# A change to a kernel

A Trainium2 kernel in raw Bass. Each change is traced through the code before it is run; then its result is given, and at the end why.

## The inputs

From the reference program:

~~~python
kernel_name = 'mk_adj_preln_d1_adj_r2_351932'
_drawn_inputs = setup_inputs
def setup_inputs(seed: int=0):
    np.random.seed(seed)
    _w = jnp.asarray
    def _rec_inputs():
        import jax
        import jax.numpy as jnp
        _gk = jax.random.key(seed)
        x = 0.0001732 + 1 * jax.random.normal(jax.random.fold_in(_gk, 1), (5120, 64), jnp.float32)
        _w = (1.0 + jnp.arange(5120, dtype=jnp.float32)) ** (-0.5)
        _w = _w / _w.mean()
        _pij = jnp.clip(0.00078125 * _w[:, None] * _w[None, :], 0.0, 1.0)
        _a = jax.random.uniform(jax.random.fold_in(_gk, 2), (5120, 5120)) < _pij
        _af = _a.astype(jnp.float32)
        _af = _af * jax.random.uniform(jax.random.fold_in(_gk, 3), (5120, 5120), jnp.float32, 0.05, 0.02)
        adj = _af
        return (x, adj)
    x, adj = _rec_inputs()
    def _L0_gnn_setup():
        import jax, jax.numpy as jnp
        import numpy as np
        N_USERS = 2048
        N_ITEMS = 3072
        EMB = 64
        LN_EPS = 1e-05
        key = jax.random.key(seed)
        ks = jax.random.split(key, 10)
        N = N_USERS + N_ITEMS
        ego = jax.random.normal(ks[0], (N, EMB), jnp.float32)
        adj = (jax.random.uniform(ks[1], (N, N), jnp.float32) < 0.01).astype(jnp.float32) * 0.02
        xav = float(np.sqrt(6.0 / (EMB + EMB)))
        W_u = jax.random.uniform(ks[2], (EMB, EMB), jnp.float32, -xav, xav)
        W_i = jax.random.uniform(ks[3], (EMB, EMB), jnp.float32, -xav, xav)
        diag_u = jax.random.uniform(ks[4], (N_USERS,), jnp.float32, 0.99, 1.01)
        diag_i = jax.random.uniform(ks[5], (N_ITEMS,), jnp.float32, 0.99, 1.01)
        par_u = jax.random.uniform(ks[6], (2,), jnp.float32, 0.0, 0.99)
        par_i = jax.random.uniform(ks[7], (2,), jnp.float32, 0.0, 0.99)
        ln_gamma = jnp.ones((EMB,), jnp.float32)
        ln_beta = jnp.zeros((EMB,), jnp.float32)
        return {'ego_embeddings': ego, 'adj': adj, 'W_u': W_u, 'diag_u': diag_u, 'par_u': par_u, 'W_i': W_i, 'diag_i': diag_i, 'par_i': par_i, 'ln_gamma': ln_gamma, 'ln_beta': ln_beta}
    _L0_gnn_all = _L0_gnn_setup()
    _L0_gnn_in = {k: v for k, v in _L0_gnn_all.items() if k in ('W_u', 'diag_u', 'par_u', 'W_i', 'diag_i', 'par_i', 'ln_gamma', 'ln_beta')}
    del _L0_gnn_all
    return {'x': x, 'adj': adj, 'L0_gnn_W_u': _L0_gnn_in['W_u'], 'L0_gnn_diag_u': _L0_gnn_in['diag_u'], 'L0_gnn_par_u': _L0_gnn_in['par_u'], 'L0_gnn_W_i': _L0_gnn_in['W_i'], 'L0_gnn_diag_i': _L0_gnn_in['diag_i'], 'L0_gnn_par_i': _L0_gnn_in['par_i'], 'L0_gnn_ln_gamma': _L0_gnn_in['ln_gamma'], 'L0_gnn_ln_beta': _L0_gnn_in['ln_beta']}
def setup_inputs(seed=0):
    import zlib
    import numpy as np
    out = dict(_drawn_inputs(seed))
    spreads = {'L0_gnn_ln_gamma': (1.0, 0.2), 'L0_gnn_ln_beta': (0.0, 0.1)}
    factors = {'L0_gnn_diag_u': 8.0, 'L0_gnn_W_i': 2.924, 'L0_gnn_diag_i': 8.0}
    for name, (base, spread) in spreads.items():
        noise = np.random.default_rng([zlib.crc32(name.encode()), seed]).standard_normal(out[name].shape)
        drawn = base * np.exp(spread * noise) if base else spread * noise
        out[name] = jnp.asarray(drawn.astype(out[name].dtype))
    for name, factor in factors.items():
        out[name] = (out[name] * factor).astype(out[name].dtype)
    return out
~~~

## The kernel

This version passes the check below. Lines that stand in the diff are not repeated here, as marked.

~~~python
from contextlib import ExitStack
# ... lines 2 to 22 stand in the diff
ACT = mybir.ActivationFunctionType
AX = mybir.AxisListType
def gnn_layer(nc, x, adj_rows, adj_cols, adj_last, w_u, w_i, diag, par_u, par_i, gamma, beta, out):
    ctx = ExitStack()
    with ctx:
        def sb(name, shape):
# ... lines 29 to 37 stand in the diff
        centre = sb("centre", [P, P])
        wdiag = sb("wdiag", [P, 2, P])
        diag_s = sb("diag_s", [P, TILES])
        par = sb("par", [P, 2, 2])
        gamma_s = sb("gamma_s", [P, D])
        beta_s = sb("beta_s", [P, D])
        eps = sb("eps", [P, 1])
        centred = sb("centred", [P, 2, GT, D])
        squares = sb("squares", [P, 2, GT, D])
        scaled = sb("scaled", [P, 2, GT, D])
        mean = sb("mean", [P, 2, GT])
        var = sb("var", [P, 2, GT])
# ... lines 50 to 67 stand in the diff
        s_centre_part = sem("s_centre_part")
        s_centre = sem("s_centre")
        s_sum = sem("s_sum")
        s_mean = sem("s_mean")
        s_centred = sem("s_centred")
        s_squares = sem("s_squares")
        s_var = sem("s_var")
        s_std = sem("s_std")
        s_rstd = sem("s_rstd")
        s_scale = sem("s_scale")
        s_h = sem("s_h")
        s_dh = sem("s_dh")
        s_dh_across = sem("s_dh_across")
        s_dh_copied = sem("s_dh_copied")
        s_dhw = sem("s_dhw")
        s_dhw_copied = sem("s_dhw_copied")
        s_dhw_back = sem("s_dhw_back")
        s_e = sem("s_e")
        s_res_part = sem("s_res_part")
        s_res = sem("s_res")
        s_first_done = sem("s_first_done")
# ... lines 89 to 96 stand in the diff
        s_o_gamma = sem("s_o_gamma")
        s_o_scaled = sem("s_o_scaled")
        s_o_done = sem("s_o_done")
        s_out = sem("s_out")
        def middle_steps(eng, step):
# ... lines 102 to 119 stand in the diff
            sp.dma_start(xs[:, 0:GT, :], x[:, 0:GT, :]).then_inc(s_x[0], 16)
            sp.dma_start(diag_s[:], diag).then_inc(s_diag, 16)
            for n, v in enumerate((par_u, par_i)):
# ... lines 123 to 149 stand in the diff
            sp.wait_ge(s_out, 16 * GROUPS)
        @block.gpsimd
        def _(pool):
            nc.gpsimd.memset(eps[:], LN_EPS).then_inc(s_eps, 1)
            nc.gpsimd.memset(ident[:], 0.0).then_inc(s_zero, 1)
            nc.gpsimd.memset(wdiag[:], 0.0).then_inc(s_zero, 1)
            nc.gpsimd.memset(zeros[:], 0.0).then_inc(s_zero, 1)
            nc.gpsimd.memset(centre[:], 0.0).then_inc(s_zero, 1)
            pool.wait_ge(s_zero, 4)
            nc.gpsimd.affine_select(out=ident[:], in_=ident[:], compare_op=ALU.not_equal, fill=1.0, base=0,
                                    pattern=[[-1, P]], channel_multiplier=1).then_inc(s_ident, 1)
            for m in range(GROUPS):
                if m == 0:
                    pool.wait_ge(s_scale, 2)
                if m >= 2:
                    pool.wait_ge(s_dh_across, m - 1)
                pool.wait_ge(s_h, m + 1)
                nc.gpsimd.tensor_tensor(scaled[:, m % 2], e[:, rows_of(m), :], by_tile(diag_s[:, rows_of(m)]),
                                        ALU.mult).then_inc(s_dh, 1)
                nc.gpsimd.tensor_tensor(xs[:, rows_of(m), :], xs[:, rows_of(m), :], e[:, rows_of(m), :],
                                        ALU.add).then_inc(s_res_part, 1)
            pool.wait_ge(s_vectors, 32)
            for m in range(GROUPS):
                pool.wait_ge(s_res_part, m + 1)
                nc.gpsimd.tensor_tensor(xs[:, rows_of(m), :], xs[:, rows_of(m), :],
                                        beta_s[:].unsqueeze(1).to_broadcast([P, GT, D]),
                                        ALU.add).then_inc(s_res, 1)
            pool.wait_ge(s_res, GROUPS)
            for d in range(2):
                half = slice(D * d, D * (d + 1))
                nc.gpsimd.memset(centre[half, half], -1.0 / D).then_inc(s_centre_part, 1)
# ... lines 181 to 190 stand in the diff
                    act.dma_start(wdiag[D * d:D * (d + 1), n, D * d:D * (d + 1)], w).then_inc(s_w, 16)
            act.dma_start(gamma_s[:], gamma.partition_broadcast(P)).then_inc(s_vectors, 16)
            act.dma_start(beta_s[:], beta.partition_broadcast(P)).then_inc(s_vectors, 16)
            def square(n):
                act.wait_ge(s_centred, n + 1)
                if n >= 2:
                    act.wait_ge(s_var, n - 1)
                nc.scalar.activation(squares[:, n % 2], centred[:, n % 2], ACT.Square).then_inc(s_squares, 1)
            def square_out(m):
                n = GROUPS + m
                act.wait_ge(s_o_centred, m + 1)
                act.wait_ge(s_var, n - 1)
                nc.scalar.activation(squares[:, n % 2], turn[:, m % 2].rearrange("p (k d) -> p k d", d=D),
                                     ACT.Square).then_inc(s_squares, 1)
            def std(n):
                act.wait_ge(s_var, n + 1)
                if n == 0:
                    act.wait_ge(s_eps, 1)
                nc.scalar.activation(var[:, n % 2], var[:, n % 2], ACT.Sqrt, bias=eps[:],
                                     scale=1.0 / D).then_inc(s_std, 1)
            def dh_across(m):
                act.wait_ge(s_dh_across, m + 1)
                if m >= 2:
                    act.wait_ge(s_dhw_back, m - 1)
                nc.scalar.copy(across[:, m % 2], h_acc[:, m]).then_inc(s_dh_copied, 1)
# ... lines 216 to 253 stand in the diff
                if m + 2 < GROUPS:
# ... lines 255 to 264 stand in the diff
                act.wait_ge(s_group_done, GROUPS * PANELS + m + 1)
                if m >= 2:
                    act.wait_ge(s_o_centred, m - 1)
                nc.scalar.copy(across[:, m % 2], h_acc[:, m]).then_inc(s_o_across, 1)
                square_out(m)
                std(GROUPS + m)
        @block.vector
        def _(dve):
            def centre_rows(n, source):
                nc.vector.tensor_reduce(mean[:, n % 2], source, AX.X, ALU.add).then_inc(s_sum, 1)
                dve.wait_ge(s_sum, n + 1)
                nc.vector.tensor_scalar(mean[:, n % 2], mean[:, n % 2], 1.0 / D, None, ALU.mult).then_inc(s_mean, 1)
                dve.wait_ge(s_mean, n + 1)
                nc.vector.tensor_tensor(centred[:, n % 2], source, by_tile(mean[:, n % 2]),
                                        ALU.subtract).then_inc(s_centred, 1)
            def sum_squares(n):
                dve.wait_ge(s_squares, n + 1)
                nc.vector.tensor_reduce(var[:, n % 2], squares[:, n % 2], AX.X, ALU.add).then_inc(s_var, 1)
            def inverse_deviation(n):
                dve.wait_ge(s_std, n + 1)
                nc.vector.reciprocal(rstd[:, n % 2], var[:, n % 2]).then_inc(s_rstd, 1)
                dve.wait_ge(s_rstd, n + 1)
                return by_tile(rstd[:, n % 2])
            def centre_x(m):
                dve.wait_ge(s_x[m], 16)
                centre_rows(m, xs[:, rows_of(m), :])
            def layer_input(m):
                sum_squares(m)
                r = inverse_deviation(m)
                nc.vector.scalar_tensor_tensor(e[:, rows_of(m), :], centred[:, m % 2], 0.0, r,
                                               ALU.max, ALU.mult).then_inc(s_h, 1)
            def embed(m):
                dve.wait_ge(s_dhw_back, m + 1)
# ... lines 298 to 320 stand in the diff
                nc.vector.tensor_scalar(diag_s[:, lo:hi], diag_s[:, lo:hi], par[:, n, 0:1], par[:, n, 1:2],
                                        ALU.mult, ALU.mult).then_inc(s_scale, 1)
            for m in range(1, GROUPS + 2):
                if m < GROUPS:
                    centre_x(m)
                if m <= GROUPS:
# ... lines 327 to 333 stand in the diff
            for m in range(GROUPS):
                n = GROUPS + m
                sum_squares(n)
                if m == 0:
                    dve.wait_ge(s_vectors, 32)
                nc.vector.tensor_tensor(scaled[:, m % 2], turn[:, m % 2].rearrange("p (k d) -> p k d", d=D),
                                        gamma_rows, ALU.mult).then_inc(s_o_gamma, 1)
                r = inverse_deviation(n)
                dve.wait_ge(s_o_gamma, m + 1)
                nc.vector.tensor_tensor(scaled[:, m % 2], scaled[:, m % 2], r, ALU.mult).then_inc(s_o_scaled, 1)
                dve.wait_ge(s_o_scaled, m + 1)
                dve.wait_ge(s_res, m + 1)
                res = xs[:, rows_of(m), :].rearrange("p (s b) d -> p b s d", s=2)
                nc.vector.tensor_tensor(res, scaled[:, m % 2].rearrange("p (b s) d -> p b s d", s=2), res,
                                        ALU.add).then_inc(s_o_done, 1)
# ... lines 349 to 356 stand in the diff
                                               scaled[:, m % 2, 2 * b:2 * b + 2, :].rearrange("p k d -> p (k d)"),
                                               ident[:])
                last.then_inc(s_dh_across, 1)
            def dh_weights(m):
                if m == 0:
                    pe.wait_ge(s_w, 64)
                pe.wait_ge(s_dh_copied, m + 1)
                nc.tensor.matmul(h_acc[:, m], wdiag[:, int(m >= USER_GROUPS)], across[:, m % 2],
                                 start=True, stop=True).then_inc(s_dhw, 1)
            def dhw_turn(m):
                pe.wait_ge(s_dhw_copied, m + 1)
                for b in range(BLOCKS):
                    last = nc.tensor.transpose(h_acc[:, m, P * b:P * (b + 1)],
                                               across[:, m % 2, P * b:P * (b + 1)], ident[:])
                last.then_inc(s_dhw_back, 1)
            def clear(m):
# ... lines 373 to 384 stand in the diff
                    last.then_inc(s_first_done, 1)
                return last
            def turn_block(rows, b):
# ... lines 388 to 425 stand in the diff
                for b in range(BLOCKS):
                    last = nc.tensor.transpose(t_acc[:, P * b:P * (b + 1)], t_across[:, P * b:P * (b + 1)], ident[:])
                    if isinstance(g, int) and g == 0 and b == 0:
                        last.then_inc(s_group_done, 1)
                last.then_inc(s_t_back, 1)
# ... lines 431 to 447 stand in the diff
                    pe.wait_ge(s_centre, 1)
                pe.wait_ge(s_o_across, m + 1)
                if m >= 2:
# ... lines 451 to 478 stand in the diff
            for m in range(GROUPS):
                second_waits(LAST, m)
                second(LAST, LAST % 2, m, (0, 1))
                if m >= 1:
                    out_turn(m - 1)
                second(LAST, LAST % 2, m, (2, 3)).then_inc(s_group_done, 1)
            out_turn(GROUPS - 1)
def kernel(x, adj, L0_gnn_W_u, L0_gnn_diag_u, L0_gnn_par_u, L0_gnn_W_i, L0_gnn_diag_i, L0_gnn_par_i,
           L0_gnn_ln_gamma, L0_gnn_ln_beta):
    import concourse.bacc as bacc
    import numpy as np
    from concourse.bass_utils import run_bass_kernel_spmd
# ... lines 491 to 507 stand in the diff
        "par_u": np.asarray(L0_gnn_par_u),
        "par_i": np.asarray(L0_gnn_par_i),
        "gamma": np.asarray(L0_gnn_ln_gamma),
        "beta": np.asarray(L0_gnn_ln_beta),
    }
    nc = bacc.Bacc("TRN2", target_bir_lowering=False, num_devices=1)
    ins = [nc.dram_tensor(name, a.shape, F32, kind="ExternalInput").ap() for name, a in arrays.items()]
    out = nc.dram_tensor("out", (P, TILES, D), F32, kind="ExternalOutput").ap()
    gnn_layer(nc, *ins, out)
    got = run_bass_kernel_spmd(nc, [arrays], core_ids=[0]).results[0]["out"]
    return np.ascontiguousarray(np.swapaxes(got, 0, 1)).reshape(N, D)
~~~

## The check

Each version is built for the chip and then run in the instruction-level simulator with its race detector on. The run must end, and the outputs must be finite and agree with the reference within bounds. A version can fail by a data race, a semaphore race, a deadlock, NaN or inf, wrong values, a read of memory that it has not written, or a refusal by the build. The simulator fills memory that was never written with NaN and refuses most reads of bytes that still belong to an earlier tile.

## Change 1, to the kernel above

~~~diff
--- before.py
+++ after.py
@@ -2,21 +2,26 @@
 import concourse.bass as bass
 from concourse import mybir
 P = 128
+Q = 32
 N = 5120
 D = 64
 N_USERS = 2048
 CHUNK = 512
+CHUNKS = N // CHUNK
 PANELS = N // CHUNK
+LAST = PANELS - 1
 BLOCKS = CHUNK // P
-GROUPS = N // (2 * CHUNK)
+GROUPS = CHUNKS // 2
 GT = 2 * BLOCKS
 TILES = N // P
 USER_GROUPS = N_USERS // (2 * CHUNK)
-TURNS = GROUPS * BLOCKS // 2
-LAST = PANELS - 1
-LAST_LOADED = (0, 1, 2, 3, 4)
-LAST_TURNED = [m for m in range(GROUPS) if m not in LAST_LOADED]
 LN_EPS = 1e-5
+TURNED = (0, 4, 8)
+SHIFTED = (2, 5, 6)
+LOADED = tuple(c for c in range(CHUNKS) if c not in TURNED + SHIFTED)
+STRAIGHT = tuple(sorted(SHIFTED + LOADED))
+TURNS = len(TURNED) * BLOCKS // 2
+assert max(TURNED) > max(SHIFTED)
 F32 = mybir.dt.float32
 BF16 = mybir.dt.bfloat16
 ALU = mybir.AluOpType
@@ -29,9 +34,9 @@
             return ctx.enter_context(nc.sbuf_tensor(name, shape, F32))
         def sem(name):
             return ctx.enter_context(nc.semaphore(name))
-        turned = sb("turned", [P, 2, GROUPS, BLOCKS, CHUNK])
-        direct = sb("direct", [P, GROUPS, BLOCKS, CHUNK])
-        cols = sb("cols", [P, GROUPS, BLOCKS, CHUNK])
+        turned = sb("turned", [P, 2, len(TURNED), BLOCKS, CHUNK])
+        direct = sb("direct", [P, len(STRAIGHT), BLOCKS, CHUNK])
+        cols = sb("cols", [P, len(STRAIGHT), BLOCKS, CHUNK])
         xs = sb("xs", [P, TILES, D])
         e = sb("e", [P, TILES, D])
         ident = sb("ident", [P, P])
@@ -50,18 +55,19 @@
         rstd = sb("rstd", [P, 2, GT])
         across = sb("across", [P, 2, CHUNK])
         t_across = sb("t_across", [P, CHUNK])
+        t_parts = sb("t_parts", [P, BLOCKS, 2, D])
         t = sb("t", [P, 2, BLOCKS, D])
         zeros = ctx.enter_context(nc.sbuf_tensor("zeros", [P, CHUNK], BF16))
         h_acc = ctx.enter_context(nc.psum_tensor("h_acc", [P, GROUPS, CHUNK], F32))
         t_acc = ctx.enter_context(nc.psum_tensor("t_acc", [P, CHUNK], F32))
         turn = ctx.enter_context(nc.psum_tensor("turn", [P, 2, CHUNK], F32))
+        s_x = [sem(f"s_x{m}") for m in range(GROUPS)]
         s_diag = sem("s_diag")
         s_vectors = sem("s_vectors")
         s_w = sem("s_w")
-        s_turned = [[sem(f"s_turned{a}{m}") for m in range(GROUPS)] for a in range(2)]
-        s_direct = [sem(f"s_direct{m}") for m in range(GROUPS)]
-        s_cols = [sem(f"s_cols{m}") for m in range(GROUPS)]
-        s_x = s_cols
+        s_turned = [[sem(f"s_turned{a}{i}") for i in range(len(TURNED))] for a in range(2)]
+        s_direct = [sem(f"s_direct{i}") for i in range(len(STRAIGHT))]
+        s_cols = [sem(f"s_cols{i}") for i in range(len(LOADED))]
         s_eps = sem("s_eps")
         s_zero = sem("s_zero")
         s_ident = sem("s_ident")
@@ -89,8 +95,11 @@
         s_group_done = sem("s_group_done")
         s_turn_full = [sem(f"s_turn_full{b}") for b in range(2)]
         s_turn_kept = [sem(f"s_turn_kept{b}") for b in range(2)]
+        s_shift_full = sem("s_shift_full")
+        s_shifted = sem("s_shifted")
         s_t_across = sem("s_t_across")
         s_t_back = sem("s_t_back")
+        s_t_parts = sem("s_t_parts")
         s_t = sem("s_t")
         s_o_across = sem("s_o_across")
         s_o_centred = sem("s_o_centred")
@@ -102,18 +111,30 @@
             with eng.Fori(0, PANELS // 2 - 1) as i:
                 step(2 * i + 1, 1, i)
                 step(2 * i + 2, 0, i + 1)
-        def turned_groups(g):
-            return LAST_TURNED if isinstance(g, int) and g == LAST else list(range(GROUPS))
-        def turns_before(g, m):
-            return TURNS * (g + 1) + BLOCKS // 2 * turned_groups(g).index(m)
-        def turns_before_0(m, chunk):
-            return BLOCKS * m + BLOCKS // 2 * chunk
+        def is_last(g):
+            return isinstance(g, int) and g == LAST
+        def turns(g, c):
+            return c in TURNED and not is_last(g)
+        def turns_before(g, c):
+            return TURNS * g + BLOCKS // 2 * TURNED.index(c)
+        def shifts_before(g, c):
+            return BLOCKS * (len(SHIFTED) * g + SHIFTED.index(c))
         def turned_loads(a, half):
             return half + 2 * a
+        def as_stored(a, c):
+            return turned[:, a, TURNED.index(c)] if c in TURNED else direct[:, STRAIGHT.index(c)]
+        def transposed(g, a, c, b):
+            if c in STRAIGHT:
+                return cols[:, STRAIGHT.index(c), b]
+            if is_last(g):
+                return turned[:, 0, TURNED.index(c), b]
+            return turned[:, a, TURNED.index(c), :, P * b:P * (b + 1)]
+        def bank(b):
+            return turn[:, b % 2].rearrange("p (k r) -> p k r", k=BLOCKS)
         def rows_of(m):
             return slice(GT * m, GT * (m + 1))
-        def by_tile(v, d=D):
-            return v.unsqueeze(2).to_broadcast([P, GT, d])
+        def by_tile(v):
+            return v.unsqueeze(2).to_broadcast([P, GT, D])
         block = ctx.enter_context(nc.Block())
         @block.sync
         def _(sp):
@@ -123,27 +144,33 @@
                 sp.dma_start(par[:, n, :], v.partition_broadcast(P)).then_inc(s_diag, 16)
             def load(where, what, signal):
                 sp.dma_start(where.rearrange("p b c -> p (b c)"), what).then_inc(signal, 16)
-            def load_cols(g, m):
-                load(cols[:, m], adj_cols[g - 1, m], s_cols[m])
+            def load_rows(g, a, c):
+                load(as_stored(a, c), adj_rows[g, c],
+                     s_turned[a][TURNED.index(c)] if c in TURNED else s_direct[STRAIGHT.index(c)])
+            def load_cols(g, c):
+                load(cols[:, STRAIGHT.index(c)], adj_cols[g, LOADED.index(c)], s_cols[LOADED.index(c)])
             def step(g, a):
                 for m in range(GROUPS):
                     sp.wait_ge(s_group_done, GROUPS * (g - 1) + m + 1)
-                    load(turned[:, a, m], adj_rows[g, m, 0], s_turned[a][m])
-                    load(direct[:, m], adj_rows[g, m, 1], s_direct[m])
-                    if not (isinstance(g, int) and g == 1):
-                        load_cols(g - 1, m)
-            for m in range(GROUPS):
-                load(turned[:, 1, m], adj_rows[0, m, 0], s_turned[1][m])
-                load(direct[:, m], adj_rows[0, m, 1], s_direct[m])
+                    for c in (2 * m, 2 * m + 1):
+                        if c in SHIFTED and not (isinstance(g, int) and g == 1):
+                            sp.wait_ge(s_shifted, shifts_before(g - 1, c) + BLOCKS)
+                        load_rows(g, a, c)
+                        if c in LOADED:
+                            load_cols(g - 1, c)
+            for c in range(CHUNKS):
+                load_rows(0, 1, c)
             step(1, 1)
             with sp.Fori(1, PANELS // 2) as i:
                 step(2 * i, 0)
                 step(2 * i + 1, 1)
             for m in range(GROUPS):
                 sp.wait_ge(s_group_done, GROUPS * LAST + m + 1)
-                if m in LAST_LOADED:
-                    load(turned[:, 0, m], adj_last[LAST_LOADED.index(m)], s_turned[0][m])
-                load_cols(LAST, m)
+                for c in (2 * m, 2 * m + 1):
+                    if c in TURNED:
+                        load(turned[:, 0, TURNED.index(c)], adj_last[TURNED.index(c)], s_turned[0][TURNED.index(c)])
+                    if c in LOADED:
+                        load_cols(LAST, c)
             for m in range(GROUPS):
                 sp.wait_ge(s_o_done, m + 1)
                 sp.dma_start(out[:, rows_of(m), :], xs[:, rows_of(m), :]).then_inc(s_out, 16)
@@ -181,10 +208,16 @@
             pool.wait_ge(s_centre_part, 2)
             nc.gpsimd.affine_select(out=centre[:], in_=centre[:], compare_op=ALU.not_equal, fill=1.0 - 1.0 / D,
                                     base=0, pattern=[[-1, P]], channel_multiplier=1).then_inc(s_centre, 1)
+            def add_t(g, a):
+                pool.wait_ge(s_t_parts, g + 1)
+                nc.gpsimd.tensor_tensor(t[:, a], t_parts[:, :, 0], t_parts[:, :, 1], ALU.add).then_inc(s_t, 1)
+            add_t(0, 0)
+            middle_steps(pool, lambda g, a, half: add_t(g, a))
+            add_t(LAST, LAST % 2)
         @block.scalar
         def _(act):
             for m in range(1, GROUPS):
-                act.dma_start(xs[:, GT * m:GT * (m + 1), :], x[:, GT * m:GT * (m + 1), :]).then_inc(s_x[m], 16)
+                act.dma_start(xs[:, rows_of(m), :], x[:, rows_of(m), :]).then_inc(s_x[m], 16)
             act.wait_ge(s_zero, 4)
             for n, w in enumerate((w_u, w_i)):
                 for d in range(2):
@@ -216,38 +249,41 @@
             def dhw_across(m):
                 act.wait_ge(s_dhw, m + 1)
                 nc.scalar.copy(across[:, m % 2], h_acc[:, m]).then_inc(s_dhw_copied, 1)
-            def keep_turn(g, a, m, b):
-                act.wait_ge(s_turn_full[b % 2], turns_before(g, m) + b // 2 + 1)
-                nc.scalar.copy(turned[:, a, m, :, P * b:P * (b + 1)],
-                               turn[:, b % 2].rearrange("p (k r) -> p k r", k=BLOCKS)
-                               ).then_inc(s_turn_kept[b % 2], 1)
+            def keep_turns(g, a, c, blocks):
+                for b in blocks:
+                    act.wait_ge(s_turn_full[b % 2], turns_before(g, c) + b // 2 + 1)
+                    nc.scalar.copy(transposed(g, a, c, b), bank(b)
+                                   ).then_inc(s_turn_kept[b % 2], 1)
             def keep_t_across(g):
                 act.wait_ge(s_first_done, g + 1)
                 nc.scalar.copy(t_across[:], t_acc[:]).then_inc(s_t_across, 1)
+            def keep_t_parts(g):
+                act.wait_ge(s_t_back, g + 1)
+                nc.scalar.copy(t_parts[:].rearrange("p b s d -> p (b s d)"), t_acc[:]).then_inc(s_t_parts, 1)
             def step(g, a, half):
                 for m in range(GROUPS):
+                    chunks = [c for c in (2 * m, 2 * m + 1) if turns(g, c)]
                     if m == GROUPS - 1:
                         keep_t_across(g)
-                    if m in turned_groups(g):
-                        for b in range(1, BLOCKS, 2):
-                            keep_turn(g, a, m, b)
-            def keep_turn_0(m, chunk, blocks):
-                for b in blocks:
-                    act.wait_ge(s_turn_full[b % 2], turns_before_0(m, chunk) + b // 2 + 1)
-                    where = (turned[:, 0, m, :, P * b:P * (b + 1)],
-                             cols[:, m, b].rearrange("p (k r) -> p k r", k=BLOCKS))[chunk]
-                    nc.scalar.copy(where, turn[:, b % 2].rearrange("p (k r) -> p k r", k=BLOCKS)
-                                   ).then_inc(s_turn_kept[b % 2], 1)
+                    for c in chunks:
+                        keep_turns(g, a, c, (0, 1))
+                    if m == GROUPS - 1:
+                        keep_t_parts(g)
+                    for c in chunks:
+                        keep_turns(g, a, c, (2, 3))
+            def keep_turns_0(m, blocks):
+                for c in (2 * m, 2 * m + 1):
+                    if c in TURNED:
+                        keep_turns(0, 0, c, blocks)
             square(0)
             square(1)
             std(0)
-            keep_turn_0(0, 0, range(2))
+            keep_turns_0(0, (0, 1))
             dh_across(0)
             square(2)
             std(1)
-            keep_turn_0(0, 0, range(2, BLOCKS))
+            keep_turns_0(0, (2, 3))
             dhw_across(0)
-            keep_turn_0(0, 1, range(BLOCKS))
             for m in range(GROUPS):
                 if m + 3 < GROUPS:
                     square(m + 3)
@@ -255,10 +291,10 @@
                     std(m + 2)
                 if m + 1 < GROUPS:
                     dh_across(m + 1)
-                    keep_turn_0(m + 1, 0, range(BLOCKS))
                     dhw_across(m + 1)
-                    keep_turn_0(m + 1, 1, range(BLOCKS))
+                    keep_turns_0(m + 1, range(BLOCKS))
             keep_t_across(0)
+            keep_t_parts(0)
             middle_steps(act, step)
             step(LAST, LAST % 2, LAST // 2)
             for m in range(GROUPS):
@@ -298,23 +334,27 @@
                 dve.wait_ge(s_res_part, m + 1)
                 nc.vector.tensor_tensor(e[:, rows_of(m), :], h_acc[:, m].rearrange("p (k d) -> p k d", d=D),
                                         e[:, rows_of(m), :], ALU.add).then_inc(s_e, 1)
-            def keep_turn(g, a, m, b):
-                dve.wait_ge(s_turn_full[0], turns_before(g, m) + b // 2 + 1)
-                nc.vector.tensor_copy(turned[:, a, m, :, P * b:P * (b + 1)],
-                                      turn[:, 0].rearrange("p (k r) -> p k r", k=BLOCKS)
-                                      ).then_inc(s_turn_kept[0], 1)
-            def keep_t(g, a):
-                dve.wait_ge(s_t_back, g + 1)
-                nc.vector.tensor_reduce(t[:, a], t_acc[:].rearrange("p (b s d) -> p b d s", b=BLOCKS, s=2),
-                                        AX.X, ALU.add).then_inc(s_t, 1)
+            def keep_shifts_0(m):
+                for c in (2 * m, 2 * m + 1):
+                    if c in SHIFTED:
+                        for b in range(BLOCKS):
+                            dve.wait_ge(s_shift_full, shifts_before(0, c) + b + 1)
+                            nc.vector.tensor_copy(
+                                transposed(0, 0, c, b).rearrange("p (k r) -> p k r", k=BLOCKS),
+                                bank(b)).then_inc(s_shifted, 1)
+            def shift(c):
+                for q in range(P // Q):
+                    rows = direct[Q * q:Q * (q + 1), STRAIGHT.index(c)].rearrange("p k (b r) -> p k b r", b=BLOCKS)
+                    for u in range(P // Q):
+                        where = cols[Q * u:Q * (u + 1), STRAIGHT.index(c)].rearrange("p b (k r) -> p k b r", k=BLOCKS)
+                        last = nc.vector.transpose(where[:, :, :, Q * q:Q * (q + 1)],
+                                                   rows[:, :, :, Q * u:Q * (u + 1)])
+                    last.then_inc(s_shifted, 1)
             def step(g, a, half):
-                for m in range(GROUPS):
-                    if m in turned_groups(g):
-                        keep_turn(g, a, m, 0)
-                    if m == GROUPS - 1:
-                        keep_t(g, a)
-                    if m in turned_groups(g):
-                        keep_turn(g, a, m, 2)
+                for c in SHIFTED:
+                    dve.wait_ge(s_group_done, GROUPS * g + c // 2 + 1)
+                    dve.wait_ge(s_direct[STRAIGHT.index(c)], 16 * (g + 1))
+                    shift(c)
             centre_x(0)
             dve.wait_ge(s_diag, 48)
             for n, (lo, hi) in enumerate(((0, N_USERS // P), (N_USERS // P, TILES))):
@@ -327,7 +367,7 @@
                     layer_input(m - 1)
                 if m >= 2:
                     embed(m - 2)
-            keep_t(0, 0)
+                    keep_shifts_0(m - 2)
             middle_steps(dve, step)
             step(LAST, LAST % 2, LAST // 2)
             gamma_rows = gamma_s[:].unsqueeze(1).to_broadcast([P, GT, D])
@@ -349,8 +389,6 @@
         @block.tensor
         def _(pe):
             def dh_turn(m):
-                if m == 0:
-                    pe.wait_ge(s_ident, 1)
                 pe.wait_ge(s_dh, m + 1)
                 for b in range(BLOCKS):
                     last = nc.tensor.transpose(h_acc[:, m, P * b:P * (b + 1)],
@@ -373,12 +411,16 @@
                 pe.wait_ge(s_e, m + 1)
                 nc.tensor.matmul(h_acc[:, m], zeros[:, 0:P], zeros[:], start=True, stop=False,
                                  skip_group_check=True)
-            def first(g, buffer, loads, m):
-                pe.wait_ge(s_turned[buffer][m], 16 * loads)
-                pe.wait_ge(s_direct[m], 16 * (g + 1))
+            def first(g, a, loads, m):
+                for c in (2 * m, 2 * m + 1):
+                    if c in TURNED:
+                        pe.wait_ge(s_turned[a][TURNED.index(c)], 16 * loads)
+                    else:
+                        pe.wait_ge(s_direct[STRAIGHT.index(c)], 16 * (g + 1))
                 for k in range(BLOCKS):
-                    for s, rows in enumerate((turned[:, buffer, m, k], direct[:, m, k])):
-                        last = nc.tensor.matmul(t_acc[D * s:D * (s + 1), :], e[:, GT * m + BLOCKS * s + k, :], rows,
+                    for s in range(2):
+                        last = nc.tensor.matmul(t_acc[D * s:D * (s + 1), :], e[:, GT * m + BLOCKS * s + k, :],
+                                                as_stored(a, 2 * m + s)[:, k],
                                                 start=(m == 0 and k == 0),
                                                 stop=(m == GROUPS - 1 and k == BLOCKS - 1))
                 if m == GROUPS - 1:
@@ -388,38 +430,51 @@
                 for k in range(BLOCKS):
                     last = nc.tensor.transpose(turn[:, b % 2, P * k:P * (k + 1)], rows[:, k, P * b:P * (b + 1)],
                                                ident[:])
-                last.then_inc(s_turn_full[b % 2], 1)
+                return last
             def turn_blocks(g, a, m, blocks):
-                for b in blocks:
-                    pe.wait_ge(s_turn_kept[b % 2], turns_before(g, m) + b // 2)
-                    turn_block(turned[:, a, m], b)
-            def turn_blocks_0(m, chunk, blocks):
-                if 0 in blocks:
-                    pe.wait_ge((s_turned[1][m], s_direct[m])[chunk], 16)
-                for b in blocks:
-                    before = turns_before_0(m, chunk) + b // 2
-                    if before:
-                        pe.wait_ge(s_turn_kept[b % 2], before)
-                    turn_block((turned[:, 1, m], direct[:, m])[chunk], b)
+                for c in (2 * m, 2 * m + 1):
+                    if turns(g, c):
+                        for b in blocks:
+                            pe.wait_ge(s_turn_kept[b % 2], turns_before(g, c) + b // 2)
+                            turn_block(as_stored(a, c), b).then_inc(s_turn_full[b % 2], 1)
+            turns_0 = [(c, b) for c in range(CHUNKS) if c not in LOADED for b in range(BLOCKS)]
+            def turn_blocks_0(m, blocks):
+                for c, b in turns_0:
+                    if c // 2 != m or b not in blocks:
+                        continue
+                    if b == 0:
+                        if c in TURNED:
+                            pe.wait_ge(s_turned[1][TURNED.index(c)], 16)
+                        else:
+                            pe.wait_ge(s_direct[STRAIGHT.index(c)], 16)
+                    n = turns_0.index((c, b))
+                    if n >= 2:
+                        c_before, b_before = turns_0[n - 2]
+                        if c_before in TURNED:
+                            pe.wait_ge(s_turn_kept[b % 2], turns_before(0, c_before) + b_before // 2 + 1)
+                        else:
+                            pe.wait_ge(s_shifted, shifts_before(0, c_before) + b_before + 1)
+                    turn_block(as_stored(1, c), b).then_inc(
+                        s_turn_full[b % 2] if c in TURNED else s_shift_full, 1)
             def second_waits(g, m):
-                pe.wait_ge(s_cols[m], 16 * (g + 1))
-                if m in turned_groups(g):
-                    for b in range(2):
-                        pe.wait_ge(s_turn_kept[b], turns_before(g, m) + 2)
-                else:
-                    pe.wait_ge(s_turned[0][m], 16 * (turned_loads(0, LAST // 2) + 1))
+                for c in (2 * m, 2 * m + 1):
+                    if c in LOADED:
+                        pe.wait_ge(s_cols[LOADED.index(c)], 16 * (g + 1))
+                    elif c in SHIFTED:
+                        pe.wait_ge(s_shifted, shifts_before(g, c) + BLOCKS)
+                    elif turns(g, c):
+                        for b in range(2):
+                            pe.wait_ge(s_turn_kept[b], turns_before(g, c) + BLOCKS // 2)
+                    else:
+                        pe.wait_ge(s_turned[0][TURNED.index(c)], 16 * (turned_loads(0, LAST // 2) + 1))
                 if m == 0:
                     pe.wait_ge(s_t, g + 1)
             def second(g, a, m, blocks):
                 for b in blocks:
-                    if m in turned_groups(g):
-                        chunk0 = turned[:, a, m, :, P * b:P * (b + 1)]
-                    else:
-                        chunk0 = turned[:, 0, m, b]
-                    for s, rows in enumerate((chunk0, cols[:, m, b])):
-                        last = nc.tensor.matmul(h_acc[D * s:D * (s + 1), m], t[:, a, b, :], rows, start=False,
-                                                stop=(isinstance(g, int) and g == LAST and b == BLOCKS - 1),
-                                                skip_group_check=True)
+                    for s in range(2):
+                        last = nc.tensor.matmul(h_acc[D * s:D * (s + 1), m], t[:, a, b, :],
+                                                transposed(g, a, 2 * m + s, b), start=False,
+                                                stop=(is_last(g) and b == BLOCKS - 1), skip_group_check=True)
                 return last
             def t_turn(g):
                 pe.wait_ge(s_t_across, g + 1)
@@ -431,17 +486,14 @@
             def step(g, a, half):
                 for m in range(GROUPS):
                     if m == 0:
-                        pe.wait_ge(s_t, g)
+                        pe.wait_ge(s_t_parts, g)
                     first(g, a, turned_loads(a, half), m)
-                    turns = m in turned_groups(g)
-                    if turns:
-                        turn_blocks(g, a, m, (0, 1))
+                    turn_blocks(g, a, m, (0, 1))
                     second_waits(g - 1, m)
                     second(g - 1, 1 - a, m, (0, 1))
                     if m == GROUPS - 1:
                         t_turn(g)
-                    if turns:
-                        turn_blocks(g, a, m, (2, 3))
+                    turn_blocks(g, a, m, (2, 3))
                     second(g - 1, 1 - a, m, (2, 3)).then_inc(s_group_done, 1)
             def out_turn(m):
                 if m == 0:
@@ -451,28 +503,26 @@
                     pe.wait_ge(s_squares, GROUPS + m - 1)
                     pe.wait_ge(s_o_gamma, m - 1)
                 else:
-                    pe.wait_ge(s_turn_kept[m], TURNS * PANELS + BLOCKS // 2 * len(LAST_TURNED))
+                    pe.wait_ge(s_turn_kept[m], TURNS * LAST)
                 for b in range(BLOCKS):
                     last = nc.tensor.matmul(turn[:, m % 2, P * b:P * (b + 1)],
                                             across[:, m % 2, P * b:P * (b + 1)], centre[:], start=True, stop=True)
                 last.then_inc(s_o_centred, 1)
             pe.wait_ge(s_ident, 1)
-            turn_blocks_0(0, 0, range(2))
+            turn_blocks_0(0, (0, 1))
             dh_turn(0)
-            turn_blocks_0(0, 0, range(2, BLOCKS))
+            turn_blocks_0(0, (2, 3))
             dh_weights(0)
             dhw_turn(0)
-            turn_blocks_0(0, 1, range(BLOCKS))
             for m in range(GROUPS):
                 clear(m)
                 last = first(0, 1, 1, m)
                 if m + 1 < GROUPS:
                     last.then_inc(s_group_done, 1)
                     dh_turn(m + 1)
-                    turn_blocks_0(m + 1, 0, range(BLOCKS))
                     dh_weights(m + 1)
                     dhw_turn(m + 1)
-                    turn_blocks_0(m + 1, 1, range(BLOCKS))
+                    turn_blocks_0(m + 1, range(BLOCKS))
             t_turn(0)
             middle_steps(pe, step)
             step(LAST, LAST % 2, LAST // 2)
@@ -491,17 +541,16 @@
     def tiles(v):
         v = np.asarray(v)
         return np.ascontiguousarray(np.swapaxes(v.reshape(TILES, P, *v.shape[1:]), 0, 1))
-    by_rows = np.asarray(adj).reshape(GROUPS, 2, BLOCKS, P, PANELS, CHUNK)
-    by_cols = np.asarray(adj).reshape(GROUPS, 2, CHUNK, PANELS, BLOCKS, P)[:, 1, :, 1:]
-    last_by_cols = np.asarray(adj).reshape(GROUPS, 2, CHUNK, PANELS, BLOCKS, P)[:, 0, :, LAST]
+    by_rows = np.asarray(adj).reshape(CHUNKS, BLOCKS, P, PANELS, CHUNK)
+    by_cols = np.asarray(adj).reshape(CHUNKS, CHUNK, PANELS, BLOCKS, P)
     arrays = {
         "x": tiles(x),
-        "adj_rows": np.ascontiguousarray(by_rows.transpose(4, 0, 1, 3, 2, 5)).reshape(
-            PANELS, GROUPS, 2, P, BLOCKS * CHUNK),
-        "adj_cols": np.ascontiguousarray(by_cols.transpose(2, 0, 4, 3, 1)).reshape(
-            PANELS - 1, GROUPS, P, BLOCKS * CHUNK),
-        "adj_last": np.ascontiguousarray(last_by_cols[list(LAST_LOADED)].transpose(0, 3, 2, 1)).reshape(
-            len(LAST_LOADED), P, BLOCKS * CHUNK),
+        "adj_rows": np.ascontiguousarray(by_rows.transpose(3, 0, 2, 1, 4)).reshape(
+            PANELS, CHUNKS, P, BLOCKS * CHUNK),
+        "adj_cols": np.ascontiguousarray(by_cols[list(LOADED)].transpose(2, 0, 4, 3, 1)).reshape(
+            PANELS, len(LOADED), P, BLOCKS * CHUNK),
+        "adj_last": np.ascontiguousarray(by_cols[list(TURNED), :, LAST].transpose(0, 3, 2, 1)).reshape(
+            len(TURNED), P, BLOCKS * CHUNK),
         "w_u": np.asarray(L0_gnn_W_u),
         "w_i": np.asarray(L0_gnn_W_i),
         "diag": tiles(np.concatenate([np.asarray(L0_gnn_diag_u), np.asarray(L0_gnn_diag_i)])),
~~~

### Trace

1. The diff, hunk by hunk.
- Constants: chunks are classed TURNED (0,4,8), SHIFTED (2,5,6), LOADED (1,3,7,9); STRAIGHT is (1,2,3,5,6,7,9); TURNS is 3*4//2 = 6.
- Buffers: `turned` 2x3 chunks, `direct` 7, `cols` 7, new `t_parts`. Semaphores: `s_x` is its own list; `s_shift_full`, `s_shifted` and `s_t_parts` are new.
- Helpers: `turns`, `turns_before`, `shifts_before`, `as_stored`, `transposed`, `bank`.
- SP: loads per chunk, with a wait on `s_shifted` before SHIFTED rows.
- Pool: `add_t` writes `t`. ACT: all turn copies, plus `keep_t_parts`.
- DVE: `keep_shifts_0` from PSUM, then `shift` by 32x32 transposes.
- PE: `first`, `turn_blocks`, `turn_blocks_0`, `second_waits`, `second`, `out_turn`. Host: new array layouts.

2. Space, per partition in bytes. One chunk is 4*512*4 = 8192. `turned` 49152 + `direct` 57344 + `cols` 57344 = 163840, the same as before. `xs` and `e` 20480 give 184320. `ident`, `centre` and `wdiag` 2048 give 186368. `diag_s` 160, `par` 16, gamma and beta 512, `eps` 4 give 187060. `centred`, `squares`, `scaled` 12288 give 199348. `mean`, `var`, `rstd` 192 give 199540. `across` 4096, `t_across` 2048, `t_parts` 2048, `t` 2048 and `zeros` 1024 give 210804. The Trainium skill's SBUF page leaves about 208 KiB after descriptor scratch, so about 2,000 bytes remain, more than small padding of `par` and `eps` takes. PSUM is 5+1+2 = 8 banks.

3. Host layouts. `adj_rows[g,c]` is [p,k,col] = adj[512c+128k+p, 512g+col]. `by_cols[list(LOADED)].transpose(2,0,4,3,1)` is [g,i,p,b,col], with adj row 512c+col and column 512g+128b+p. In `by_cols[list(TURNED), :, LAST]` the separated advanced indices go to the front, which is where the list already stood: (3,512,4,128), transposed to (3,128,4,512). All three agree with `transposed`.

4. Does the DVE transpose place elements correctly? `rows` at quadrant q gives direct[32q+i, k, 128b+32u+j]; `where` at quadrant u takes cols[32u+j, b, 128k+32q+i]. Both views are [32,4,4,32], and each 32x32 block is transposed independently, which the VectorE page describes. The target needs cols[p,b,128k+r] = direct[r,k,128b+p], which matches. Sixteen instructions cover all (q,u) pairs. There is one SBUF input, so the two-input quadrant hang does not arise; partitions come from dim 0, with three free dims. The Trainium skill does not say whether the builder accepts four-dimensional views for this operation.

5. Is `s_shifted` counted correctly? `last.then_inc(s_shifted, 1)` stands in the q loop, so there are 4 per chunk, equal to BLOCKS; per panel 12. `keep_shifts_0` gives 4 per chunk too. For g=1, c=2 the wait is 4*3+4 = 16; for c=6 at g=9 it is 4*(27+2)+4 = 120, the final total. The first three transposes of each q carry no increment, but the VectorE queue is strict FIFO, and the increment on the fourth follows them.

6. Can `shift` overwrite `cols` too early? Panel 1, c=2 waits `s_group_done` 5+1+1 = 7. The prologue gives 5 (four from `first`, one from `t_turn(0)`), and step 1 gives 6 at m=0 and 7 at m=1, after `second(0,...,1)` read `cols`. At g=9, c=6 it waits 49, again step 9's m=3. `s_direct` at 16*(g+1) is this panel's load. The write is ordered on both sides.

7. Can SP overwrite `direct` under a reader? Step g waits `GROUPS*(g-1)+m+1`, which follows `first(g-1,m)`, and for SHIFTED chunks also `shifts_before(g-1, c)+BLOCKS`. The exemption at g=1 holds because panel 0 is read only by PE: `turn_blocks_0(m)` precedes `first(0,...,m)`, whose end raises group done. A SHIFTED wait can delay later loads on SP, but the DVE shift it awaits needs only PE's step g-1 and an earlier load, so no cycle arises.

8. Other loads. `cols` for LOADED: panel g-1 is loaded after step g-1's `second(g-2)`, and the wait is 16*(g+1); with `s_x` split off, panel 0 gives the first 16. `turned[1]` gets panels 0,1,3,5,7,9, and `turned_loads(1,4)` = 6. `turned[0]` gets 2,4,6,8 then `adj_last`, the fifth: `turned_loads(0, 4)+1` = 5. The last is issued after step 9's `second(8,m)`.

9. Turn banks in the prologue. The order of chunks is 0,2,4,5,6,8, four blocks each, so n-2 always names the same bank. (2,0) waits kept[0] >= 2 through (0,2); (2,2) waits `s_shifted` >= 1; (4,0) waits >= 3; (8,0) waits 8+2+1 = 11. In step 1, (0,0) waits kept[0] >= 6, chunk 8 of panel 0, which itself followed chunk 6's shift. `out_turn` waits 6*9 = 54, the total of panels 0 to 8. Two readers never share a bank at once.

10. Might the prologue deadlock? PE's (2,2) needs `keep_shifts_0(1)`, which follows `embed(1)`. That needs `dhw_turn(1)`, issued on PE before `turn_blocks_0(1)`. The preceding `layer_input(2)` needs ACT `std(2)`, placed after `square(3)`; `centre_x(3)` precedes it on DVE. ACT `dh_across(1)` and `dhw_across(1)` come before `keep_turns_0(1)`. The next trip: PE chunk 4 needs only earlier shifts, ACT keeps it after `dhw_across(2)`, then DVE drains chunk 5 after `embed(2)`. At m=4 only chunk 8 is left for ACT. Every wait points to work issued earlier along its chain.

11. The path to `t`. `t_turn(g)` gives t_acc[p,(b s d)]; ACT copies it to `t_parts`; Pool adds s=0 and s=1, SBUF only. Could ACT rewrite `t_parts` during Pool's previous add? `s_t_back` >= g+1 follows PE's `second_waits(g-1, 0)`, which waited `s_t` >= g. Could Pool rewrite `t[:, a]` while `second(g-2)` reads it? That ran in step g-1, before `t_turn(g)`. `first(g)` overwrites `t_acc` after `s_t_parts` >= g. ACT's m=4 order (across, blocks 0-1, parts, blocks 2-3) follows PE's.

12. In-place turns. `turn_blocks` follows `first(g,m)` on PE, and each ACT copy waits the full bank, so the stored rows have been read. The identity wait dropped from `dh_turn` stays in `pe.wait_ge(s_ident, 1)` ahead of everything on PE.

13. Weighing: no fault was found. The riskiest new access is the DVE write of `cols` in `shift`; `dve.wait_ge(s_group_done, GROUPS * g + c // 2 + 1)` closes its overwrite hazard and `s_shifted` its reads. What remains is the builder's acceptance of the four-dimensional transpose and the narrow space margin. The forecast is a pass.

Verdict before the run: it passes the check (chance of passing: 82 in 100).

### Result

The version passed the check.

## Why change 1 passed

A near version deadlocked:

~~~text
DeadlockException: Deadlock detected!
simulate(): machine quiescent with 21 timeline(s) still parked — deadlock:
  core 0 I-1092: parked on SemWait { wait: SyncWait { sync_type: semaphore, id: 143, ant_name: Some("s_dhw_copied"), wait_mode: sem_ge_imm, wait_value: Some(3), wait_reg: None }, receive_overhead_ns: 29 }
  core 0 I-365: parked on SemWait { wait: SyncWait { sync_type: semaphore, id: 138, ant_name: Some("s_h"), wait_mode: sem_ge_imm, wait_value: Some(5), wait_reg: None }, receive_overhead_ns: 35 }
[cut]
~~~

From that version to this one:

~~~diff
--- before.py
+++ after.py
@@ -292,7 +292,6 @@
                 if m + 1 < GROUPS:
                     dh_across(m + 1)
-                    keep_turns_0(m + 1, (0, 1))
                     dhw_across(m + 1)
-                    keep_turns_0(m + 1, (2, 3))
+                    keep_turns_0(m + 1, range(BLOCKS))
             keep_t_across(0)
             keep_t_parts(0)
~~~

The tightest place is the prologue ring between PE and ACT. PE issues `dh_turn(m + 1)`, `dh_weights(m + 1)`, `dhw_turn(m + 1)` and only then `turn_blocks_0(m + 1, range(BLOCKS))`. `dhw_turn` waits `s_dhw_copied`, which ACT raises in `dhw_across`. So ACT must not wait for this group's turned blocks before `dhw_across(m + 1)`. The passing kernel keeps that order: `dh_across`, `dhw_across`, then `keep_turns_0(m + 1, range(BLOCKS))`.

The near version had `keep_turns_0(m + 1, (0, 1))` between the two. Group 1 holds chunks 2 and 3, neither in `TURNED`, so nothing blocks. Group 2 holds chunk 4: ACT waits `s_turn_full`, PE waits `s_dhw_copied` >= 3 in `dhw_turn(2)`, and each is behind the other. I-1092 prints exactly that wait. DVE then likely stands in `embed(2)`, so `s_h` stops at 4, and I-365, likely Pool at m = 4, waits for 5.

Group 0 keeps the interleaving safely, because PE interleaves `turn_blocks_0(0, (0, 1))` in the same way. The deciding rule, in-order waits on each engine, follows from the code and the message. Behaviour on a chip is not run.

The trace in hindsight. The forecast was right. Step 10 decided it: it set `dhw_turn(1)` before `turn_blocks_0(1)` on PE and ACT's `dhw_across(1)` before `keep_turns_0(1)`, and followed chunk 4 with ACT keeping it "after `dhw_across(2)`".

One statement there is false: "PE chunk 4 needs only earlier shifts". Blocks 0 and 1 wait `s_shifted` >= 3 and >= 4; blocks 2 and 3 wait `s_turn_kept` >= 3 on their bank, for ACT's copies of chunk 4's blocks 0 and 1. The conclusion survives, since ACT can make those copies by then.

The result settles the doubts of steps 2, 4 and 13 for this build and simulator: the space fits and the four-dimensional `nc.vector.transpose` is accepted with right values.

To carry over. When a change reorders turns or their bank drains in an in-order queue, compare the draining queue's order with the producer's for each group that really has work, here group 2 with chunk 4, since a group with none passes either way.
